# A change to a kernel

A Trainium2 kernel in raw Bass. Each change is traced through the code before it is run; then its result is given, and at the end why.

## The inputs

From the reference program:

~~~python
kernel_name = 'mk_prb_d2_jaxref_r8_7497d0'
~~~

The reference program's inputs, by name, type and shape:

~~~text
L0_attn_x: float32 [1, 2048, 128]
L0_attn_wq: float32 [1024, 128]
L0_attn_w_kv_down: float32 [64, 128]
L0_attn_w_k_up: float32 [1024, 64]
L0_attn_w_v_up: float32 [1024, 64]
L0_attn_wo: float32 [128, 1024]
L0_ffn_weight: float32 [128, 128]
L0_ffn_ln_gamma: float32 [128]
L0_ffn_ln_beta: float32 [128]
L1_attn_q_weight: float32 [128, 16, 8]
L1_attn_v_weight: float32 [128, 16, 8]
L1_attn_out_w: float32 [128, 128]
L1_attn_out_b: float32 [128]
L1_ffn_cn_w1: float32 [128, 128]
L1_ffn_cn_b1: float32 [128]
L1_ffn_cn_w2: float32 [128, 64]
L1_ffn_cn_b2: float32 [64]
L1_ffn_cn_w3: float32 [64, 32]
L1_ffn_cn_b3: float32 [32]
L1_ffn_cn_w4: float32 [32, 1]
L1_ffn_cn_b4: float32 [1]
L1_ffn_gc_w1: float32 [128, 64]
L1_ffn_gc_b1: float32 [64]
L1_ffn_gc_w2: float32 [64, 32]
L1_ffn_gc_b2: float32 [32]
L1_ffn_gc_w3: float32 [32, 1]
L1_ffn_gc_b3: float32 [1]
L1_ffn_adaptive_range: float32 [1]
~~~

## The kernel

This version passes the check below. Parts that the changes do not touch are left out, as marked.

~~~python
from contextlib import ExitStack
import concourse.bass as bass
from concourse import mybir
F32 = mybir.dt.float32
BF16 = mybir.dt.bfloat16
F16 = mybir.dt.float16
I32 = mybir.dt.int32
ALU = mybir.AluOpType
ACT = mybir.ActivationFunctionType
AX = mybir.AxisListType
P = 128
S = 2048
D = 128
H = 16
HD = 64
L = 64
PAIRS = H // 2
CH = 512
NCH = S // CH
NT = S // P
UNITS = sum((4 * c + 4) // 2 for c in range(NCH))
LAG = 2
HIGH_LAG = 4
PBUF = 4
MSHIFT = 2048.0
NEG = -1.0e30
LN_EPS, FFN_EPS, EPS, QB = 1e-5, 1e-3, 1e-5, 128.0
UNIT = [(c, k) for c in range(NCH) for k in range(0, 4 * c + 4, 2)]
CHUNK_END = {u: c for u, (c, k) in enumerate(UNIT) if k == 4 * c + 2}
PIECES = [(t, k, min(CH, (t + 1) * P - k)) for t in range(NT) for k in range(0, (t + 1) * P, CH)]
MAX_SLOTS = range(2, 16)
PER_SLOT = 3
ROPES = 4 * NCH
def works_of_slot(w, rope, max_b, max_a):
    e, u = divmod(w, UNITS)
    before, after = [], []
    if rope and w < ROPES:
        before.append(("rope", w))
    if (max_b, max_a)[e] and u in MAX_SLOTS:
        n = (u - MAX_SLOTS[0]) * PER_SLOT
        before += [("max", p) for p in range(n, min(n + PER_SLOT, len(PIECES)))]
    if (max_b, max_a)[e] and u == MAX_SLOTS[-1] + 1:
        before.append(("mrow", 0))
    for lag, kind in ((1, "sum"), (2, "out")):
        v = w - lag
        if v >= 0 and v % UNITS in CHUNK_END:
            after.append((kind, (v // UNITS) * NCH + CHUNK_END[v % UNITS]))
    return before, after
def plan(first, rope, max_b, max_a):
    n, slots = first, []
    for w in range(2 * UNITS):
        before, after = works_of_slot(w, rope, max_b, max_a)
        if w == 2 * UNITS - 1:
            after += [("sum", 2 * NCH - 1), ("out", 2 * NCH - 1)]
        before = [(kind, a, n + j) for j, (kind, a) in enumerate(before)]
        n += len(before)
        after = [(kind, a, n + j) for j, (kind, a) in enumerate(after)]
        n += len(after)
        slots.append((before, after))
    return slots, n
PROLOGUE_WORKS = [("rope", r) for r in range(ROPES)] + [("max", p) for p in range(len(PIECES))] + [("mrow", 0)]
BODY, _end = plan(len(PROLOGUE_WORKS), True, True, True)
PER_PAIR = _end - len(PROLOGUE_WORKS)
assert PER_PAIR % 2 == 0
LAST, _ = plan(len(PROLOGUE_WORKS), False, True, False)
MAXES = len(PIECES)
def build(nc, x, wqT, wqpT, wkT, wkpT, wv, woT, mats, cols, rows, cosT, sinT, out):
    with ExitStack() as ctx:
        def sb(name, shape, dt=F32):
            return ctx.enter_context(nc.sbuf_tensor(name, shape, dt))
        def ps(name, shape):
            return ctx.enter_context(nc.psum_tensor(name, shape, F32))
        def sem(name):
            return ctx.enter_context(nc.semaphore(name))
        ST = ps("ST", [P, 2, 2, CH])
        WK = ps("WK", [P, 2, CH])
        OU = ps("OU", [P, CH])
        RS = ps("RS", [P, CH])
        X = sb("X", [P, NT, D])
        XN = sb("XN", [P, NT, D])
        ACC = sb("ACC", [P, NT, D])
        XNT = sb("XNT", [P, S])
        XH = sb("XH", [P, S], F16)
        XL = sb("XL", [P, S], F16)
        LT = sb("LT", [P, S], F16)
        LS = sb("LS", [P, NT, 2, L], F16)
        COS = sb("COS", [P, S])
        SIN = sb("SIN", [P, S])
        WQH = sb("WQH", [P, 2, H * HD], F16)
        WQL = sb("WQL", [P, 2, H * HD], F16)
        WKH = sb("WKH", [P, 2, H * HD], F16)
        WKL = sb("WKL", [P, 2, H * HD], F16)
        GG = sb("GG", [P, H * D])
        MA = sb("MA", [P, mats.shape[1]])
        CO = sb("CO", [P, cols.shape[1]])
        RW = sb("RW", [1, rows.shape[1]])
        QS = sb("QS", [P, 2, S], F16)
        QM = sb("QM", [HD + 2, 2, S], F16)
        KK = sb("KK", [P, 2, S], F16)
        KL = sb("KL", [HD + 2, 2, S], F16)
        SG = sb("SG", [P, 4, S], F16)
        RA = sb("RA", [P, 2, CH])
        RB = sb("RB", [P, 2, CH])
        PR = sb("PR", [P, PBUF, 2, CH])
        PL = sb("PL", [P, PBUF, 2, CH], F16)
        OS = sb("OS", [P, 2, CH])
        RSS = sb("RSS", [P, 2, CH])
        RL = sb("RL", [P, 2, 4])
        MP = sb("MP", [P, NT, 4])
        NM = sb("NM", [P, NT])
        MM = sb("MM", [P, 2, NT], F16)
        MT = sb("MT", [2 * NT, P], F16)
        ST6 = sb("ST6", [P, NT, 6])
        MV = sb("MV", [P, NT, 2])
        SD = sb("SD", [P, NT])
        RD = sb("RD", [P, NT])
        AM = sb("AM", [P, 4])
        AMG = sb("AMG", [P, 4])
        EX = sb("EX", [P, 4])
        IV = sb("IV", [P, 4])
        SC = sb("SC", [P, 8])
        TC = sb("TC", [P, 16])
        ONE = sb("ONE", [P, 32], BF16)
        IDB = sb("IDB", [P, P], BF16)
        IDH = sb("IDH", [P, P], F16)
        MK = sb("MK", [P, 2, P], BF16)
        SEL = sb("SEL", [P, 1])
        EPSC = sb("EPSC", [P, 2])
        WT = sb("WT", [P, 2 * D])
        RAW = PR[:, :, :, :].rearrange("p b j n -> p (b j n)")
        WQ = RAW[:, 0:2 * H * HD].rearrange("p (a n) -> p a n", a=2)
        WKU = RAW[:, 2 * H * HD:4 * H * HD].rearrange("p (a n) -> p a n", a=2)
        WV = QS[0:HD, :, :].bitcast(F32).rearrange("p s n -> p (s n)").rearrange("p (h a l) -> p h a l", h=H, a=2)
        WO = KK[0:HD, :, :].bitcast(F32).rearrange("p s n -> p (s n)").rearrange("p (h m) -> p h m", h=H)
        Z = SG[:, 0:2, :].bitcast(F32).rearrange("p a n -> p (a n)").rearrange("p (t d) -> p t d", d=D)
        ZT = XNT
        PH = PR[:, :, :, :].bitcast(BF16).rearrange("p b j (n two) -> p b j n two", two=2)[:, :, :, :, 1]
        def mat(n, rows_=P, cols_=D):
            return MA[0:rows_, n * D:n * D + cols_]
# ... lines 140 to 158 left out
        rope_ready, max_ready, mrow_ready = sem("rope_ready"), sem("max_ready"), sem("mrow_ready")
        sum_ready, out_ready = sem("sum_ready"), sem("out_ready")
        rope_copied, rope_product, rope_summed = sem("rope_copied"), sem("rope_product"), sem("rope_summed")
        high_ready, low_ready = sem("high_ready"), sem("low_ready")
        stacked = [sem("slot0_stacked"), sem("slot1_stacked")]
        piece_done, mneg_ready, mparts_ready = sem("piece_done"), sem("mneg_ready"), sem("mparts_ready")
        mt_copied, mrow_stacked = sem("mt_copied"), sem("mrow_stacked")
        scores_ready, probs_ready, low_probs = sem("scores_ready"), sem("probs_ready"), sem("low_probs")
        unit_summed, chunk_copied = sem("unit_summed"), sem("chunk_copied")
        rl_ready, acc_ready = sem("rl_ready"), sem("acc_ready")
# ... lines 169 to 174 left out
        block = ctx.enter_context(nc.Block())
        def bank_of(n):
            return n % 2
        def bank_read(kind, a, e, i):
            if kind == "rope":
                return rope_copied, i * ROPES + a + 1
            if kind == "max":
                return piece_done, i * (2 * MAXES) + (e + 1) * MAXES + a + 1
            if kind == "mrow":
                return mt_copied, i * 2 + e + 2
            if kind == "sum":
                return rl_ready, i * (2 * NCH) + a + 1
            return acc_ready, i * (2 * NCH) + NCH + a + 1
        @block.sync
        def _(sp):
            sp.dma_start(X[:, :, :], x.rearrange("(t p) d -> p t d", p=P)).then_inc(x_in, 16)
            sp.dma_start(MA[:, :], mats).then_inc(m_in, 16)
            sp.dma_start(CO[:, :], cols).then_inc(m_in, 16)
            sp.dma_start(RW[:, :], rows).then_inc(m_in, 16)
            sp.dma_start(WQ[:, 0, :], wqT).then_inc(w_in, 16)
            sp.dma_start(WQ[:, 1, :], wqpT).then_inc(w_in, 16)
            for half in range(2):
                sp.dma_start(WKU[half * L:half * L + L, 0, :], wkT).then_inc(w_in, 16)
                sp.dma_start(WKU[half * L:half * L + L, 1, :], wkpT).then_inc(w_in, 16)
            sp.dma_start(COS[:, :], cosT).then_inc(t_in, 16)
            sp.dma_start(SIN[:, :], sinT).then_inc(t_in, 16)
            for half in range(2):
                sp.dma_start(WV[:, :, half, :], wv.rearrange("(h d) l -> d h l", d=HD)).then_inc(g_in, 16)
            sp.dma_start(WO[:, :, :], woT.rearrange("(h d) m -> d h m", d=HD)).then_inc(g_in, 16)
            def stack(slot, i):
                q0 = slot * HD
                for dst, part in ((QS[0:HD, slot, :], 0), (QS[HD:P, slot, :], 1), (QM[0:HD, slot, :], 0),
                                  (KK[0:HD, slot, :], 2), (KK[HD:P, slot, :], 2), (KL[0:HD, slot, :], 3)):
                    sp.dma_start(dst, SG[q0:q0 + HD, part, :]).then_inc(stacked[slot], 16)
            def mrows(slot, h):
                sp.wait_ge(mt_copied, h + 1)
                for j in range(2):
                    sp.dma_start(QM[HD + j:HD + j + 1, slot, :], MT[j * NT:(j + 1) * NT, :])\
                        .then_inc(mrow_stacked, 16)
            sp.wait_ge(low_ready, 2 * NCH)
            sp.wait_ge(high_ready, 2 * NCH)
            stack(0, 0)
            stack(1, 0)
            mrows(0, 0)
            def pair(i, more):
                mrows(1, i * 2 + 1)
                if more:
                    sp.wait_ge(low_ready, i * (2 * NCH) + 4 * NCH)
                    sp.wait_ge(high_ready, i * (2 * NCH) + 4 * NCH)
                    sp.wait_ge(scores_ready, i * (2 * UNITS) + UNITS)
                    stack(0, i)
                    mrows(0, i * 2 + 2)
                    sp.wait_ge(scores_ready, i * (2 * UNITS) + 2 * UNITS)
                    stack(1, i)
            with sp.Fori(0, PAIRS - 1) as i:
                pair(i, True)
            pair(PAIRS - 1, False)
            for c in range(NCH):
                sp.wait_ge(y_done, c + 1)
                sp.dma_start(out.rearrange("(t p) d -> p t d", p=P)[:, 4 * c:4 * c + 4, :],
                             X[:, 4 * c:4 * c + 4, :]).then_inc(stored, 16)
            sp.wait_ge(stored, 16 * NCH)
        @block.tensor
        def _(pe):
# ... lines 239 to 285 left out
            def rope(r, n, pair_):
                kind, c, swapped = r // (2 * NCH), r // 2 % NCH, r % 2
                bank = WK[:, bank_of(n), :]
                cs = slice(c * CH, (c + 1) * CH)
                def w(t):
                    return t[:, swapped, 0:P] if isinstance(pair_, int) and pair_ == 0 else t[:, swapped, bass.ds(pair_ * P, P)]
                if kind == 0:
                    pe.matmul(bank, w(WQH), XH[:, cs], start=True, stop=False)
                    pe.matmul(bank, w(WQH), XL[:, cs], start=False, stop=False)
                    mm = pe.matmul(bank, w(WQL), XH[:, cs], start=False, stop=True)
                else:
                    pe.matmul(bank, w(WKH), LT[:, cs], start=True, stop=False)
                    mm = pe.matmul(bank, w(WKL), LT[:, cs], start=False, stop=True)
                mm.then_inc(rope_ready, 1)
            def max_piece(p, n, slot):
                t, k, w = PIECES[p]
                bank = WK[:, bank_of(n), 0:w]
                diagonal = k + w == (t + 1) * P
                mm = pe.matmul(bank, QS[:, slot, t * P:(t + 1) * P], KK[:, slot, k:k + w],
                               start=True, stop=not diagonal)
                if diagonal:
                    mm = pe.matmul(WK[:, bank_of(n), w - P:w], IDB[:, :], MK[:, 0, :], start=False, stop=True)
                mm.then_inc(max_ready, 1)
            def mrow(n, h):
                pe.wait_ge(mparts_ready, h + 1)
                pe.transpose(WK[:, bank_of(n), :].bitcast(F16)[0:2 * NT, 0:P],
                             MM[:, :, :].rearrange("p a t -> p (a t)"), IDH[:, :]).then_inc(mrow_ready, 1)
            def scores(g):
                slot, (c, k0) = g // UNITS % 2, UNIT[g % UNITS]
                for j in range(2):
                    k = k0 + j
                    n0 = max(0, k - 4 * c) * P
                    bank = ST[:, g % 2, j, n0:CH]
                    q = slice(c * CH + n0, (c + 1) * CH)
                    diagonal = k >= 4 * c
                    pe.matmul(bank, KK[:, slot, k * P:(k + 1) * P], QS[:, slot, q], start=True, stop=False)
                    mm = pe.matmul(bank, KL[:, slot, k * P:(k + 1) * P], QM[:, slot, q],
                                   start=False, stop=not diagonal)
                    if diagonal:
                        mm = pe.matmul(ST[:, g % 2, j, n0:n0 + P], IDB[:, :], MK[:, 1, :],
                                       start=False, stop=True)
                mm.then_inc(scores_ready, 1)
            def values(g):
                c, k0 = UNIT[g % UNITS]
                b = g % PBUF
                n0 = [max(0, k0 + j - 4 * c) * P for j in range(2)]
                for j in range(2):
                    pe.matmul(OU[:, n0[j]:CH], LS[:, k0 + j, :, :].rearrange("p a l -> p (a l)"),
                              PH[:, b, j, n0[j]:CH], start=(k0 + j == 0), stop=False, skip_group_check=True)
                for j in range(2):
                    pe.matmul(OU[HD * j:HD * j + HD, n0[j]:CH], LS[:, k0 + j, 0, :], PL[:, b, j, n0[j]:CH],
                              start=False, stop=(k0 == 4 * c + 2), skip_group_check=True)
                for j in range(2):
                    row = 0 if c == 0 else 64 * j
                    for part, src in enumerate((PH, PL)):
                        mm = pe.matmul(RS[row + 32 * part:row + 32 * part + 32, n0[j]:CH], ONE[:, :],
                                       src[:, b, j, n0[j]:CH], start=(k0 == 0 and (j == 0 or c > 0)),
                                       stop=(k0 == 4 * c + 2), skip_group_check=True)
                mm.then_inc(unit_summed, 1)
            def sums(ch, n):
                for t in range(4):
                    rows_ = HD if ch % NCH == 0 else P
                    mm = pe.matmul(WK[:, bank_of(n), t:t + 1], RSS[0:rows_, ch % 2, t * P:(t + 1) * P],
                                   SEL[0:rows_, :], start=True, stop=True, skip_group_check=True)
                mm.then_inc(sum_ready, 1)
            def outs(ch, n, i):
                e = ch // NCH
                g = (GG[:, bass.ds(i * (2 * D) + e * D, D)] if not isinstance(i, int)
                     else GG[:, (2 * i + e) * D:(2 * i + e + 1) * D])
                for t in range(4):
                    mm = pe.matmul(WK[:, bank_of(n), t * P:(t + 1) * P], OS[:, ch % 2, t * P:(t + 1) * P], g,
                                   start=True, stop=True, skip_group_check=True)
                mm.then_inc(out_ready, 1)
            def pair(i, slots, more):
                units = i * (2 * UNITS)
                used = []
                def take_bank(kind, a, e):
                    if len(used) < 2:
                        pe.wait_ge(acc_ready, i * (2 * NCH) + NCH)
                        pe.wait_ge(mt_copied, i * 2 + 1)
                    else:
                        pe.wait_ge(*bank_read(*used[-2], i))
                    used.append((kind, a, e))
                for w, (before, after) in enumerate(slots):
                    e = w // UNITS
                    for kind, a, n in before:
                        take_bank(kind, a, e)
                        if kind == "rope":
                            rope(a, n, i + 1)
                        elif kind == "mrow":
                            mrow(n, i * 2 + e + 1)
                        else:
                            if a == 0:
                                pe.wait_ge(stacked[1 - e], i * 96 + 96 * (e + 1))
                            max_piece(a, n, 1 - e)
                    g = w + LAG
                    if g < 2 * UNITS or more:
                        if g % UNITS == 0:
                            pe.wait_ge(mrow_stacked, i * 64 + 32 * (g // UNITS) + 32)
                        pe.wait_ge(probs_ready, units + g - 1)
                        scores(g)
                    c, k0 = UNIT[w % UNITS]
                    if w == 0:
                        pe.wait_ge(acc_ready, i * (2 * NCH) + NCH)
                    elif k0 == 0:
                        pe.wait_ge(chunk_copied, i * (2 * NCH) + e * NCH + c)
                    pe.wait_ge(low_probs, units + w + 1)
                    values(w)
                    for kind, a, n in after:
                        take_bank(kind, a, e)
                        pe.wait_ge(chunk_copied, i * (2 * NCH) + a + 1)
                        if kind == "sum":
                            sums(a, n)
                        else:
                            outs(a, n, i)
            for n, (kind, a) in enumerate(PROLOGUE_WORKS):
                if n >= 2:
                    was, b = PROLOGUE_WORKS[n - 2]
                    pe.wait_ge(rope_product if was == "rope" else piece_done, b + 1)
                if kind == "rope":
                    rope(a, n, 0)
                elif kind == "max":
                    if a == 0:
                        pe.wait_ge(stacked[0], 96)
                    max_piece(a, n, 0)
                else:
                    mrow(n, 0)
            pe.wait_ge(mrow_stacked, 32)
            for g in range(LAG):
                scores(g)
            with pe.Fori(0, PAIRS - 1) as i:
                pair(i, BODY, True)
            pair(PAIRS - 1, LAST, False)
            pe.wait_ge(chunk_copied, H * NCH)
            pe.matmul(OU[:, 0:D], mat(V1), mat(Q1), start=True, stop=True).then_inc(m1_ready, 1)
            pe.wait_ge(m1_copied, 1)
            pe.matmul(OU[:, 0:D], WT[:, 0:D], mat(WO1T), start=True, stop=True).then_inc(m1_ready, 1)
# ... lines 423 to 471 left out
        def _(v):
            chain = [0]
            def link(ins):
                chain[0] += 1
                ins.then_inc(dve, 1)
                v.wait_ge(dve, chain[0])
# ... lines 478 to 490 left out
            v.memset(MP[:, :, :], -3.0e38)
            v.memset(KL[HD:HD + 2, :, :], MSHIFT)
# ... lines 493 to 586 left out
            def max_of(p, n, h):
                t, k, w = PIECES[p]
                v.wait_ge(max_ready, h * MAXES + p + 1)
                v.tensor_reduce(MP[:, t, k // CH:k // CH + 1], WK[:, bank_of(n), 0:w], AX.X, ALU.max)\
                    .then_inc(piece_done, 1)
            def mparts(h):
                v.wait_ge(piece_done, h * MAXES + MAXES)
                v.tensor_reduce(NM[:, :], MP[:, :, :], AX.X, ALU.max).then_inc(mneg_ready, 1)
                v.wait_ge(mneg_ready, h * 2 + 1)
                v.tensor_scalar(MM[:, 0, :], NM[:, :], -1.0 / MSHIFT, None, ALU.mult).then_inc(mneg_ready, 1)
                v.wait_ge(mneg_ready, h * 2 + 2)
                v.scalar_tensor_tensor(out=MM[:, 1, :], in0=NM[:, :], scalar=-1.0 / MSHIFT, in1=MM[:, 0, :],
                                       op0=ALU.mult, op1=ALU.subtract).then_inc(mparts_ready, 1)
            def mrow_copy(n, h):
                v.wait_ge(mrow_ready, h + 1)
                v.tensor_copy(MT[:, :], WK[:, bank_of(n), :].bitcast(F16)[0:2 * NT, 0:P])\
                    .then_inc(mt_copied, 1)
            def low_of(g, units):
                c, k0 = UNIT[g % UNITS]
                b = g % PBUF
                v.wait_ge(probs_ready, units + g + 1)
                if k0 < 4 * c:
                    last = v.tensor_tensor(PL[:, b, :, :], PR[:, b, :, :], PH[:, b, :, :], ALU.subtract)
                else:
                    for j in range(2):
                        n0 = (k0 + j - 4 * c) * P
                        last = v.tensor_tensor(PL[:, b, j, n0:CH], PR[:, b, j, n0:CH], PH[:, b, j, n0:CH],
                                               ALU.subtract)
                last.then_inc(low_probs, 1)
            def recip(ch, n, chunks):
                v.wait_ge(sum_ready, chunks + ch + 1)
                v.reciprocal(RL[:, ch % 2, :], WK[:, bank_of(n), 0:4]).then_inc(rl_ready, 1)
            def add_out(ch, n, chunks):
                c = ch % NCH
                v.wait_ge(out_ready, chunks + ch + 1)
                v.wait_ge(rl_ready, chunks + ch + 1)
                v.wait_ge(acc_ready, chunks + ch + NCH)
                for t in range(4):
                    a = ACC[:, 4 * c + t, :]
                    last = v.scalar_tensor_tensor(out=a, in0=WK[:, bank_of(n), t * P:(t + 1) * P],
                                                  scalar=RL[:, ch % 2, t:t + 1], in1=a,
                                                  op0=ALU.mult, op1=ALU.add)
                last.then_inc(acc_ready, 1)
            def works(items, i, e):
                h = i * 2 + e + 1
                for kind, a, n in items:
                    if kind == "max":
                        if a == 0:
                            v.wait_ge(mneg_ready, h * 2)
                        max_of(a, n, h)
                        if a == MAXES - 1:
                            v.wait_ge(mrow_ready, h)
                            mparts(h)
                    elif kind == "mrow":
                        v.wait_ge(mrow_stacked, h * 32)
                        mrow_copy(n, h)
                    elif kind == "sum":
                        recip(a, n, i * (2 * NCH))
                    elif kind == "out":
                        add_out(a, n, i * (2 * NCH))
            def pair(i, slots):
                for w, (before, after) in enumerate(slots):
                    low_of(w, i * (2 * UNITS))
                    works(before, i, w // UNITS)
                    works(after, i, w // UNITS)
            for n, (kind, a) in enumerate(PROLOGUE_WORKS):
                if kind == "rope":
# ... lines 654 to 657 left out
                    v.tensor_tensor(RB[:, swapped, :], WK[:, bank_of(n), :],
                                    (COS, SIN)[swapped][:, c * CH:(c + 1) * CH], ALU.mult)\
                        .then_inc(rope_product, 1)
                elif kind == "max":
                    max_of(a, n, 0)
                    if a == MAXES - 1:
                        mparts(0)
                else:
                    mrow_copy(n, 0)
            with v.Fori(0, PAIRS - 1) as i:
                pair(i, BODY)
            pair(PAIRS - 1, LAST)
            v.wait_ge(acc_ready, H * NCH + 4)
            for t in range(NT):
                last = v.bn_stats(ST6[:, t, :], ACC[:, t, :])
# ... lines 673 to 710 left out
        def _(act):
# ... lines 712 to 725 left out
            def high(k, n):
                kind, c = divmod(k, NCH)
                act.wait_ge(rope_summed, n + 1)
                act.activation(SG[:, 2 * kind, c * CH:(c + 1) * CH], RB[:, 0, :], ACT.Copy).then_inc(high_ready, 1)
            def probs(g, units):
                c, k0 = UNIT[g % UNITS]
                act.wait_ge(scores_ready, units + g + 1)
                act.wait_ge(unit_summed, units + g + 1)
                if k0 < 4 * c:
                    last = act.activation(PR[:, g % PBUF, :, :], ST[:, g % 2, :, :], ACT.Exp, scale=SC[:, 0:1])
                else:
                    for j in range(2):
                        n0 = (k0 + j - 4 * c) * P
                        last = act.activation(PR[:, g % PBUF, j, n0:CH], ST[:, g % 2, j, n0:CH], ACT.Exp,
                                              scale=SC[:, 0:1])
                last.then_inc(probs_ready, 1)
            def copy_chunk(ch, w, i):
                act.wait_ge(unit_summed, i * (2 * UNITS) + PBUF + w + 1)
                if ch >= 2:
                    act.wait_ge(out_ready, i * (2 * NCH) + ch - 1)
                else:
                    act.wait_ge(acc_ready, i * (2 * NCH) + NCH)
                rows_ = HD if ch % NCH == 0 else P
                act.activation(RSS[0:rows_, ch % 2, :], RS[0:rows_, :], ACT.Copy)
                act.activation(OS[:, ch % 2, :], OU[:, :], ACT.Copy).then_inc(chunk_copied, 1)
            def rope_copy(r, n, i):
                act.wait_ge(rope_ready, i * ROPES + ROPES + r + 1)
                act.wait_ge(rope_product, i * ROPES + ROPES + r - 1)
                act.activation(RA[:, r % 2, :], WK[:, bank_of(n), :], ACT.Copy).then_inc(rope_copied, 1)
            def pair(i, slots, more):
                for w, (before, after) in enumerate(slots):
                    if more and w >= HIGH_LAG and w % 2 == 0 and (w - HIGH_LAG) // 2 < 2 * NCH:
                        k = (w - HIGH_LAG) // 2
                        if k == 0:
                            act.wait_ge(stacked[0], i * 96 + 96)
                            act.wait_ge(stacked[1], i * 96 + 96)
                        high(k, i * (2 * NCH) + 2 * NCH + k)
                    for kind, a, n in before:
                        if kind == "rope":
                            rope_copy(a, n, i)
                    if w + LAG < 2 * UNITS or more:
                        probs(w + LAG, i * (2 * UNITS))
                    if w % UNITS in CHUNK_END:
                        copy_chunk(w // UNITS * NCH + CHUNK_END[w % UNITS], w, i)
# ... lines 770 to 811 left out
            def rotated(k):
                kind, c = divmod(k, NCH)
                return 2 * kind, slice(c * CH, (c + 1) * CH)
            def add(k, n):
                pool.wait_ge(rope_product, n * 2 + 2)
                pool.tensor_tensor(RB[:, 0, :], RB[:, 0, :], RB[:, 1, :], ALU.add).then_inc(rope_summed, 1)
# ... lines 818 to 853 left out
def kernel(**inputs):
# ... lines 855 to 859 left out
    def swapped(w):
        return w.reshape(H, 2, HD // 2, -1)[:, ::-1].reshape(H * HD, -1)
# ... lines 862 to 866 left out
    def every(v, n=P):
        return np.broadcast_to(v.reshape(1, -1), (n, v.size))
# ... lines 869 to 892 left out
    args = {k: nc.dram_tensor(k, a.shape, mb.dt.from_np(a.dtype), kind="ExternalInput").ap()
            for k, a in arrays.items()}
    args["out"] = nc.dram_tensor("out", (S, D), F32, kind="ExternalOutput").ap()
# ... lines 896 to 899 left out
~~~

## The check

Each version is built for the chip and then run in the instruction-level simulator with its race detector on. The run must end, and the outputs must be finite and agree with the reference within bounds. A version can fail by a data race, a semaphore race, a deadlock, NaN or inf, wrong values, a read of memory that it has not written, or a refusal by the build. The simulator fills memory that was never written with NaN and refuses most reads of bytes that still belong to an earlier tile.

## Change 1, to the kernel above

~~~diff
--- before.py
+++ after.py
@@ -28,42 +28,49 @@
 UNIT = [(c, k) for c in range(NCH) for k in range(0, 4 * c + 4, 2)]
 CHUNK_END = {u: c for u, (c, k) in enumerate(UNIT) if k == 4 * c + 2}
 PIECES = [(t, k, min(CH, (t + 1) * P - k)) for t in range(NT) for k in range(0, (t + 1) * P, CH)]
-MAX_SLOTS = range(2, 16)
-PER_SLOT = 3
+MAXES = len(PIECES)
+PER_SLOT = 2
+AHEAD = 12
 ROPES = 4 * NCH
-def works_of_slot(w, rope, max_b, max_a):
-    e, u = divmod(w, UNITS)
-    before, after = [], []
-    if rope and w < ROPES:
-        before.append(("rope", w))
-    if (max_b, max_a)[e] and u in MAX_SLOTS:
-        n = (u - MAX_SLOTS[0]) * PER_SLOT
-        before += [("max", p) for p in range(n, min(n + PER_SLOT, len(PIECES)))]
-    if (max_b, max_a)[e] and u == MAX_SLOTS[-1] + 1:
-        before.append(("mrow", 0))
+ROPE_FIRST = 2
+SLOTS = 2 * UNITS
+CHUNK_MAXED = {max(p for p, (t, _, _) in enumerate(PIECES) if t // 4 == c): c for c in range(NCH)}
+def works_of_slot(w, more):
+    def pieces(w):
+        e, p = divmod((w + AHEAD) * PER_SLOT, MAXES)
+        return [(e, p + j) for j in range(PER_SLOT)] if e < 2 or more else []
+    first, second, last = [], [], []
+    for e, p in pieces(w - 1):
+        if p in CHUNK_MAXED:
+            first.append(("mrow", CHUNK_MAXED[p], e))
+    for (e, p), place in zip(pieces(w), (first, second)):
+        place.append(("max", p, e))
+    if more and 0 <= w - ROPE_FIRST < ROPES:
+        second.append(("rope", w - ROPE_FIRST, 2))
     for lag, kind in ((1, "sum"), (2, "out")):
-        v = w - lag
-        if v >= 0 and v % UNITS in CHUNK_END:
-            after.append((kind, (v // UNITS) * NCH + CHUNK_END[v % UNITS]))
-    return before, after
-def plan(first, rope, max_b, max_a):
+        e, u = divmod(w - lag, UNITS)
+        if e >= 0 and u in CHUNK_END:
+            last.append((kind, CHUNK_END[u], e))
+    if w == SLOTS - 1:
+        last += [("sum", NCH - 1, 1), ("out", NCH - 1, 1)]
+    return first, second, last
+def plan(first, more):
     n, slots = first, []
-    for w in range(2 * UNITS):
-        before, after = works_of_slot(w, rope, max_b, max_a)
-        if w == 2 * UNITS - 1:
-            after += [("sum", 2 * NCH - 1), ("out", 2 * NCH - 1)]
-        before = [(kind, a, n + j) for j, (kind, a) in enumerate(before)]
-        n += len(before)
-        after = [(kind, a, n + j) for j, (kind, a) in enumerate(after)]
-        n += len(after)
-        slots.append((before, after))
+    for w in range(SLOTS):
+        places = []
+        for place in works_of_slot(w, more):
+            places.append([(*use, n + j) for j, use in enumerate(place)])
+            n += len(place)
+        slots.append(places)
     return slots, n
-PROLOGUE_WORKS = [("rope", r) for r in range(ROPES)] + [("max", p) for p in range(len(PIECES))] + [("mrow", 0)]
-BODY, _end = plan(len(PROLOGUE_WORKS), True, True, True)
-PER_PAIR = _end - len(PROLOGUE_WORKS)
+PROLOGUE = [("rope", r) for r in range(ROPES)]
+for _p in range(AHEAD * PER_SLOT):
+    PROLOGUE += [("max", _p)] + ([("mrow", CHUNK_MAXED[_p])] if _p in CHUNK_MAXED else [])
+PROLOGUE.pop()
+BODY, _end = plan(len(PROLOGUE), True)
+PER_PAIR = _end - len(PROLOGUE)
 assert PER_PAIR % 2 == 0
-LAST, _ = plan(len(PROLOGUE_WORKS), False, True, False)
-MAXES = len(PIECES)
+LAST, _ = plan(len(PROLOGUE), False)
 def build(nc, x, wqT, wqpT, wkT, wkpT, wv, woT, mats, cols, rows, cosT, sinT, out):
     with ExitStack() as ctx:
         def sb(name, shape, dt=F32):
@@ -95,9 +102,9 @@
         CO = sb("CO", [P, cols.shape[1]])
         RW = sb("RW", [1, rows.shape[1]])
         QS = sb("QS", [P, 2, S], F16)
-        QM = sb("QM", [HD + 2, 2, S], F16)
+        QM = sb("QM", [HD + 1, 2, S], F16)
         KK = sb("KK", [P, 2, S], F16)
-        KL = sb("KL", [HD + 2, 2, S], F16)
+        KL = sb("KL", [HD + 1, 2, S], F16)
         SG = sb("SG", [P, 4, S], F16)
         RA = sb("RA", [P, 2, CH])
         RB = sb("RB", [P, 2, CH])
@@ -108,8 +115,8 @@
         RL = sb("RL", [P, 2, 4])
         MP = sb("MP", [P, NT, 4])
         NM = sb("NM", [P, NT])
-        MM = sb("MM", [P, 2, NT], F16)
-        MT = sb("MT", [2 * NT, P], F16)
+        MM = sb("MM", [P, 2, 4], F16)
+        MT = sb("MT", [4, 2, P], F16)
         ST6 = sb("ST6", [P, NT, 6])
         MV = sb("MV", [P, NT, 2])
         SD = sb("SD", [P, NT])
@@ -162,7 +169,7 @@
         high_ready, low_ready = sem("high_ready"), sem("low_ready")
         stacked = [sem("slot0_stacked"), sem("slot1_stacked")]
         piece_done, mneg_ready, mparts_ready = sem("piece_done"), sem("mneg_ready"), sem("mparts_ready")
-        mt_copied, mrow_stacked = sem("mt_copied"), sem("mrow_stacked")
+        mt_copied, mrow_stacked = sem("mt_copied"), [sem("mrow_stacked0"), sem("mrow_stacked1")]
         scores_ready, probs_ready, low_probs = sem("scores_ready"), sem("probs_ready"), sem("low_probs")
         unit_summed, chunk_copied = sem("unit_summed"), sem("chunk_copied")
         rl_ready, acc_ready = sem("rl_ready"), sem("acc_ready")
@@ -179,12 +186,11 @@
             if kind == "rope":
                 return rope_copied, i * ROPES + a + 1
             if kind == "max":
-                return piece_done, i * (2 * MAXES) + (e + 1) * MAXES + a + 1
+                return piece_done, i * (2 * MAXES) + e * MAXES + a + 1
+            chunks = i * (2 * NCH) + e * NCH + a
             if kind == "mrow":
-                return mt_copied, i * 2 + e + 2
-            if kind == "sum":
-                return rl_ready, i * (2 * NCH) + a + 1
-            return acc_ready, i * (2 * NCH) + NCH + a + 1
+                return mt_copied, chunks + 1
+            return (rl_ready, chunks + 1) if kind == "sum" else (acc_ready, chunks + NCH + 1)
         @block.sync
         def _(sp):
             sp.dma_start(X[:, :, :], x.rearrange("(t p) d -> p t d", p=P)).then_inc(x_in, 16)
@@ -201,31 +207,33 @@
             for half in range(2):
                 sp.dma_start(WV[:, :, half, :], wv.rearrange("(h d) l -> d h l", d=HD)).then_inc(g_in, 16)
             sp.dma_start(WO[:, :, :], woT.rearrange("(h d) m -> d h m", d=HD)).then_inc(g_in, 16)
-            def stack(slot, i):
+            def stack(slot):
                 q0 = slot * HD
                 for dst, part in ((QS[0:HD, slot, :], 0), (QS[HD:P, slot, :], 1), (QM[0:HD, slot, :], 0),
                                   (KK[0:HD, slot, :], 2), (KK[HD:P, slot, :], 2), (KL[0:HD, slot, :], 3)):
                     sp.dma_start(dst, SG[q0:q0 + HD, part, :]).then_inc(stacked[slot], 16)
-            def mrows(slot, h):
-                sp.wait_ge(mt_copied, h + 1)
-                for j in range(2):
-                    sp.dma_start(QM[HD + j:HD + j + 1, slot, :], MT[j * NT:(j + 1) * NT, :])\
-                        .then_inc(mrow_stacked, 16)
+            def mrow(i, e, c):
+                sp.wait_ge(mt_copied, i * (2 * NCH) + e * NCH + c + 1)
+                sp.dma_start(QM[HD:HD + 1, e % 2, c * CH:(c + 1) * CH], MT[:, c % 2, :]).then_inc(mrow_stacked[c % 2], 16)
             sp.wait_ge(low_ready, 2 * NCH)
             sp.wait_ge(high_ready, 2 * NCH)
-            stack(0, 0)
-            stack(1, 0)
-            mrows(0, 0)
+            stack(0)
+            stack(1)
+            mrow(0, 0, 0)
+            mrow(0, 0, 1)
             def pair(i, more):
-                mrows(1, i * 2 + 1)
+                for e, c in ((0, 2), (0, 3), (1, 0), (1, 1)):
+                    mrow(i, e, c)
                 if more:
                     sp.wait_ge(low_ready, i * (2 * NCH) + 4 * NCH)
                     sp.wait_ge(high_ready, i * (2 * NCH) + 4 * NCH)
-                    sp.wait_ge(scores_ready, i * (2 * UNITS) + UNITS)
-                    stack(0, i)
-                    mrows(0, i * 2 + 2)
-                    sp.wait_ge(scores_ready, i * (2 * UNITS) + 2 * UNITS)
-                    stack(1, i)
+                    sp.wait_ge(scores_ready, i * SLOTS + UNITS)
+                    stack(0)
+                for e, c in ((1, 2), (1, 3)) + (((2, 0), (2, 1)) if more else ()):
+                    mrow(i, e, c)
+                if more:
+                    sp.wait_ge(scores_ready, i * SLOTS + SLOTS)
+                    stack(1)
             with sp.Fori(0, PAIRS - 1) as i:
                 pair(i, True)
             pair(PAIRS - 1, False)
@@ -306,14 +314,13 @@
                 if diagonal:
                     mm = pe.matmul(WK[:, bank_of(n), w - P:w], IDB[:, :], MK[:, 0, :], start=False, stop=True)
                 mm.then_inc(max_ready, 1)
-            def mrow(n, h):
-                pe.wait_ge(mparts_ready, h + 1)
-                pe.transpose(WK[:, bank_of(n), :].bitcast(F16)[0:2 * NT, 0:P],
-                             MM[:, :, :].rearrange("p a t -> p (a t)"), IDH[:, :]).then_inc(mrow_ready, 1)
-            def scores(g):
+            def mrow(c, n, chunks):
+                pe.wait_ge(mparts_ready, chunks + 1)
+                pe.transpose(WK[:, bank_of(n), :].bitcast(F16)[0:4, 0:P], MM[:, c % 2, :], IDH[:, :])\
+                    .then_inc(mrow_ready, 1)
+            def scores(g, j):
                 slot, (c, k0) = g // UNITS % 2, UNIT[g % UNITS]
-                for j in range(2):
-                    k = k0 + j
+                for k in (k0 + j,):
                     n0 = max(0, k - 4 * c) * P
                     bank = ST[:, g % 2, j, n0:CH]
                     q = slice(c * CH + n0, (c + 1) * CH)
@@ -324,7 +331,8 @@
                     if diagonal:
                         mm = pe.matmul(ST[:, g % 2, j, n0:n0 + P], IDB[:, :], MK[:, 1, :],
                                        start=False, stop=True)
-                mm.then_inc(scores_ready, 1)
+                if j == 1:
+                    mm.then_inc(scores_ready, 1)
             def values(g):
                 c, k0 = UNIT[g % UNITS]
                 b = g % PBUF
@@ -342,48 +350,59 @@
                                        src[:, b, j, n0[j]:CH], start=(k0 == 0 and (j == 0 or c > 0)),
                                        stop=(k0 == 4 * c + 2), skip_group_check=True)
                 mm.then_inc(unit_summed, 1)
-            def sums(ch, n):
+            def sums(e, c, n):
+                rows_ = HD if c == 0 else P
                 for t in range(4):
-                    rows_ = HD if ch % NCH == 0 else P
-                    mm = pe.matmul(WK[:, bank_of(n), t:t + 1], RSS[0:rows_, ch % 2, t * P:(t + 1) * P],
+                    mm = pe.matmul(WK[:, bank_of(n), t:t + 1], RSS[0:rows_, c % 2, t * P:(t + 1) * P],
                                    SEL[0:rows_, :], start=True, stop=True, skip_group_check=True)
                 mm.then_inc(sum_ready, 1)
-            def outs(ch, n, i):
-                e = ch // NCH
+            def outs(e, c, n, i):
                 g = (GG[:, bass.ds(i * (2 * D) + e * D, D)] if not isinstance(i, int)
                      else GG[:, (2 * i + e) * D:(2 * i + e + 1) * D])
                 for t in range(4):
-                    mm = pe.matmul(WK[:, bank_of(n), t * P:(t + 1) * P], OS[:, ch % 2, t * P:(t + 1) * P], g,
+                    mm = pe.matmul(WK[:, bank_of(n), t * P:(t + 1) * P], OS[:, c % 2, t * P:(t + 1) * P], g,
                                    start=True, stop=True, skip_group_check=True)
                 mm.then_inc(out_ready, 1)
             def pair(i, slots, more):
-                units = i * (2 * UNITS)
+                units = i * SLOTS
                 used = []
-                def take_bank(kind, a, e):
+                def work(kind, a, e, n):
                     if len(used) < 2:
                         pe.wait_ge(acc_ready, i * (2 * NCH) + NCH)
-                        pe.wait_ge(mt_copied, i * 2 + 1)
+                        pe.wait_ge(piece_done, i * (2 * MAXES) + AHEAD * PER_SLOT)
                     else:
                         pe.wait_ge(*bank_read(*used[-2], i))
                     used.append((kind, a, e))
-                for w, (before, after) in enumerate(slots):
+                    if kind == "rope":
+                        rope(a, n, i + 1)
+                    elif kind == "mrow":
+                        mrow(a, n, i * (2 * NCH) + e * NCH + a)
+                    elif kind == "max":
+                        if a == 0:
+                            pe.wait_ge(stacked[e % 2], i * 96 + 96 * (e // 2 + 1))
+                        max_piece(a, n, e % 2)
+                    else:
+                        pe.wait_ge(chunk_copied, i * (2 * NCH) + e * NCH + a + 1)
+                        if kind == "sum":
+                            sums(e, a, n)
+                        else:
+                            outs(e, a, n, i)
+                for w, (first, second, last) in enumerate(slots):
                     e = w // UNITS
-                    for kind, a, n in before:
-                        take_bank(kind, a, e)
-                        if kind == "rope":
-                            rope(a, n, i + 1)
-                        elif kind == "mrow":
-                            mrow(n, i * 2 + e + 1)
-                        else:
-                            if a == 0:
-                                pe.wait_ge(stacked[1 - e], i * 96 + 96 * (e + 1))
-                            max_piece(a, n, 1 - e)
                     g = w + LAG
-                    if g < 2 * UNITS or more:
-                        if g % UNITS == 0:
-                            pe.wait_ge(mrow_stacked, i * 64 + 32 * (g // UNITS) + 32)
+                    made = g < SLOTS or more
+                    for use in first:
+                        work(*use)
+                    if made:
+                        c, k0 = UNIT[g % UNITS]
+                        if k0 == 0:
+                            pe.wait_ge(mrow_stacked[c % 2], i * 64 + 32 * (g // UNITS) + 16 * (c // 2) + 16)
                         pe.wait_ge(probs_ready, units + g - 1)
-                        scores(g)
+                        scores(g, 0)
+                    for use in second:
+                        work(*use)
+                    if made:
+                        scores(g, 1)
                     c, k0 = UNIT[w % UNITS]
                     if w == 0:
                         pe.wait_ge(acc_ready, i * (2 * NCH) + NCH)
@@ -391,17 +410,12 @@
                         pe.wait_ge(chunk_copied, i * (2 * NCH) + e * NCH + c)
                     pe.wait_ge(low_probs, units + w + 1)
                     values(w)
-                    for kind, a, n in after:
-                        take_bank(kind, a, e)
-                        pe.wait_ge(chunk_copied, i * (2 * NCH) + a + 1)
-                        if kind == "sum":
-                            sums(a, n)
-                        else:
-                            outs(a, n, i)
-            for n, (kind, a) in enumerate(PROLOGUE_WORKS):
+                    for use in last:
+                        work(*use)
+            for n, (kind, a) in enumerate(PROLOGUE):
                 if n >= 2:
-                    was, b = PROLOGUE_WORKS[n - 2]
-                    pe.wait_ge(rope_product if was == "rope" else piece_done, b + 1)
+                    was, b = PROLOGUE[n - 2]
+                    pe.wait_ge({"rope": rope_product, "max": piece_done, "mrow": mt_copied}[was], b + 1)
                 if kind == "rope":
                     rope(a, n, 0)
                 elif kind == "max":
@@ -409,10 +423,11 @@
                         pe.wait_ge(stacked[0], 96)
                     max_piece(a, n, 0)
                 else:
-                    mrow(n, 0)
-            pe.wait_ge(mrow_stacked, 32)
+                    mrow(a, n, a)
+            pe.wait_ge(mrow_stacked[0], 16)
             for g in range(LAG):
-                scores(g)
+                scores(g, 0)
+                scores(g, 1)
             with pe.Fori(0, PAIRS - 1) as i:
                 pair(i, BODY, True)
             pair(PAIRS - 1, LAST, False)
@@ -488,8 +503,7 @@
             v.memset(EPSC[:, 1:2], FFN_EPS)
             v.memset(ONE[:, :], 1.0)
             v.memset(SEL[:, :], 0.0)
-            v.memset(MP[:, :, :], -3.0e38)
-            v.memset(KL[HD:HD + 2, :, :], MSHIFT)
+            v.memset(KL[HD:HD + 1, :, :], MSHIFT)
             link(v.memset(RSS[:, :, :], 0.0))
             for q in range(4):
                 last = v.memset(SEL[32 * q:32 * q + 1, :], 1.0)
@@ -589,18 +603,21 @@
                 v.wait_ge(max_ready, h * MAXES + p + 1)
                 v.tensor_reduce(MP[:, t, k // CH:k // CH + 1], WK[:, bank_of(n), 0:w], AX.X, ALU.max)\
                     .then_inc(piece_done, 1)
-            def mparts(h):
-                v.wait_ge(piece_done, h * MAXES + MAXES)
-                v.tensor_reduce(NM[:, :], MP[:, :, :], AX.X, ALU.max).then_inc(mneg_ready, 1)
-                v.wait_ge(mneg_ready, h * 2 + 1)
-                v.tensor_scalar(MM[:, 0, :], NM[:, :], -1.0 / MSHIFT, None, ALU.mult).then_inc(mneg_ready, 1)
-                v.wait_ge(mneg_ready, h * 2 + 2)
-                v.scalar_tensor_tensor(out=MM[:, 1, :], in0=NM[:, :], scalar=-1.0 / MSHIFT, in1=MM[:, 0, :],
-                                       op0=ALU.mult, op1=ALU.subtract).then_inc(mparts_ready, 1)
-            def mrow_copy(n, h):
-                v.wait_ge(mrow_ready, h + 1)
-                v.tensor_copy(MT[:, :], WK[:, bank_of(n), :].bitcast(F16)[0:2 * NT, 0:P])\
-                    .then_inc(mt_copied, 1)
+            def mneg(c, i, e):
+                chunks = i * (2 * NCH) + e * NCH + c
+                v.wait_ge(piece_done, (i * (2 * MAXES) + e * MAXES) + max(p for p, d in CHUNK_MAXED.items() if d == c) + 1)
+                best = MP[:, 4 * c:4 * c + 4, 0]
+                if c:
+                    v.tensor_reduce(NM[:, 4 * c:4 * c + 4], MP[:, 4 * c:4 * c + 4, 0:c + 1], AX.X, ALU.max)\
+                        .then_inc(mneg_ready, 1)
+                    best = NM[:, 4 * c:4 * c + 4]
+                    v.wait_ge(mneg_ready, i * (2 * NCH - 2) + e * (NCH - 1) + c)
+                if not (isinstance(i, int) and i == 0 and e == 0 and c < 2):
+                    v.wait_ge(mrow_ready, chunks - 1)
+                v.tensor_scalar(MM[:, c % 2, :], best, -1.0 / MSHIFT, None, ALU.mult).then_inc(mparts_ready, 1)
+            def mrow_copy(c, n, chunks):
+                v.wait_ge(mrow_ready, chunks + 1)
+                v.tensor_copy(MT[:, c % 2, :], WK[:, bank_of(n), :].bitcast(F16)[0:4, 0:P]).then_inc(mt_copied, 1)
             def low_of(g, units):
                 c, k0 = UNIT[g % UNITS]
                 b = g % PBUF
@@ -613,43 +630,44 @@
                         last = v.tensor_tensor(PL[:, b, j, n0:CH], PR[:, b, j, n0:CH], PH[:, b, j, n0:CH],
                                                ALU.subtract)
                 last.then_inc(low_probs, 1)
-            def recip(ch, n, chunks):
-                v.wait_ge(sum_ready, chunks + ch + 1)
-                v.reciprocal(RL[:, ch % 2, :], WK[:, bank_of(n), 0:4]).then_inc(rl_ready, 1)
-            def add_out(ch, n, chunks):
-                c = ch % NCH
-                v.wait_ge(out_ready, chunks + ch + 1)
-                v.wait_ge(rl_ready, chunks + ch + 1)
-                v.wait_ge(acc_ready, chunks + ch + NCH)
+            def recip(c, n, chunks):
+                v.wait_ge(sum_ready, chunks + 1)
+                v.reciprocal(RL[:, c % 2, :], WK[:, bank_of(n), 0:4]).then_inc(rl_ready, 1)
+            def add_out(c, n, chunks):
+                v.wait_ge(out_ready, chunks + 1)
+                v.wait_ge(rl_ready, chunks + 1)
+                v.wait_ge(acc_ready, chunks + NCH)
                 for t in range(4):
                     a = ACC[:, 4 * c + t, :]
                     last = v.scalar_tensor_tensor(out=a, in0=WK[:, bank_of(n), t * P:(t + 1) * P],
-                                                  scalar=RL[:, ch % 2, t:t + 1], in1=a,
+                                                  scalar=RL[:, c % 2, t:t + 1], in1=a,
                                                   op0=ALU.mult, op1=ALU.add)
                 last.then_inc(acc_ready, 1)
-            def works(items, i, e):
-                h = i * 2 + e + 1
-                for kind, a, n in items:
+            def works(uses, i):
+                for kind, a, e, n in uses:
+                    h = i * 2 + e
+                    chunks = i * (2 * NCH) + e * NCH + a
                     if kind == "max":
-                        if a == 0:
-                            v.wait_ge(mneg_ready, h * 2)
+                        t, k, _ = PIECES[a]
+                        if k == 0 and t % 4 == 0:
+                            v.wait_ge(mparts_ready, i * (2 * NCH) + e * NCH + t // 4)
                         max_of(a, n, h)
-                        if a == MAXES - 1:
-                            v.wait_ge(mrow_ready, h)
-                            mparts(h)
+                        if a in CHUNK_MAXED:
+                            mneg(CHUNK_MAXED[a], i, e)
                     elif kind == "mrow":
-                        v.wait_ge(mrow_stacked, h * 32)
-                        mrow_copy(n, h)
+                        v.wait_ge(mrow_stacked[a % 2], i * 64 + 32 * e + 16 * (a // 2))
+                        mrow_copy(a, n, chunks)
                     elif kind == "sum":
-                        recip(a, n, i * (2 * NCH))
+                        recip(a, n, chunks)
                     elif kind == "out":
-                        add_out(a, n, i * (2 * NCH))
+                        add_out(a, n, chunks)
             def pair(i, slots):
-                for w, (before, after) in enumerate(slots):
-                    low_of(w, i * (2 * UNITS))
-                    works(before, i, w // UNITS)
-                    works(after, i, w // UNITS)
-            for n, (kind, a) in enumerate(PROLOGUE_WORKS):
+                for w, (first, second, last) in enumerate(slots):
+                    low_of(w, i * SLOTS)
+                    works(first, i)
+                    works(second, i)
+                    works(last, i)
+            for n, (kind, a) in enumerate(PROLOGUE):
                 if kind == "rope":
                     r, c, swapped = a, a // 2 % NCH, a % 2
                     v.wait_ge(rope_ready, r + 1)
@@ -660,10 +678,10 @@
                         .then_inc(rope_product, 1)
                 elif kind == "max":
                     max_of(a, n, 0)
-                    if a == MAXES - 1:
-                        mparts(0)
+                    if a in CHUNK_MAXED:
+                        mneg(CHUNK_MAXED[a], 0, 0)
                 else:
-                    mrow_copy(n, 0)
+                    mrow_copy(a, n, a)
             with v.Fori(0, PAIRS - 1) as i:
                 pair(i, BODY)
             pair(PAIRS - 1, LAST)
@@ -739,34 +757,35 @@
                         last = act.activation(PR[:, g % PBUF, j, n0:CH], ST[:, g % 2, j, n0:CH], ACT.Exp,
                                               scale=SC[:, 0:1])
                 last.then_inc(probs_ready, 1)
-            def copy_chunk(ch, w, i):
-                act.wait_ge(unit_summed, i * (2 * UNITS) + PBUF + w + 1)
-                if ch >= 2:
-                    act.wait_ge(out_ready, i * (2 * NCH) + ch - 1)
+            def copy_chunk(e, c, w, i):
+                act.wait_ge(unit_summed, i * SLOTS + PBUF + w + 1)
+                if e == 0 and c < 2:
+                    act.wait_ge(acc_ready, i * (2 * NCH) + NCH)
                 else:
-                    act.wait_ge(acc_ready, i * (2 * NCH) + NCH)
-                rows_ = HD if ch % NCH == 0 else P
-                act.activation(RSS[0:rows_, ch % 2, :], RS[0:rows_, :], ACT.Copy)
-                act.activation(OS[:, ch % 2, :], OU[:, :], ACT.Copy).then_inc(chunk_copied, 1)
+                    act.wait_ge(out_ready, i * (2 * NCH) + e * NCH + c - 1)
+                rows_ = HD if c == 0 else P
+                act.activation(RSS[0:rows_, c % 2, :], RS[0:rows_, :], ACT.Copy)
+                act.activation(OS[:, c % 2, :], OU[:, :], ACT.Copy).then_inc(chunk_copied, 1)
             def rope_copy(r, n, i):
                 act.wait_ge(rope_ready, i * ROPES + ROPES + r + 1)
                 act.wait_ge(rope_product, i * ROPES + ROPES + r - 1)
                 act.activation(RA[:, r % 2, :], WK[:, bank_of(n), :], ACT.Copy).then_inc(rope_copied, 1)
             def pair(i, slots, more):
-                for w, (before, after) in enumerate(slots):
-                    if more and w >= HIGH_LAG and w % 2 == 0 and (w - HIGH_LAG) // 2 < 2 * NCH:
-                        k = (w - HIGH_LAG) // 2
+                for w, (first, second, last) in enumerate(slots):
+                    k, odd = divmod(w - ROPE_FIRST - HIGH_LAG, 2)
+                    if more and not odd and 0 <= k < 2 * NCH:
                         if k == 0:
                             act.wait_ge(stacked[0], i * 96 + 96)
                             act.wait_ge(stacked[1], i * 96 + 96)
                         high(k, i * (2 * NCH) + 2 * NCH + k)
-                    for kind, a, n in before:
+                    for kind, a, e, n in second:
                         if kind == "rope":
                             rope_copy(a, n, i)
-                    if w + LAG < 2 * UNITS or more:
-                        probs(w + LAG, i * (2 * UNITS))
-                    if w % UNITS in CHUNK_END:
-                        copy_chunk(w // UNITS * NCH + CHUNK_END[w % UNITS], w, i)
+                    if w + LAG < SLOTS or more:
+                        probs(w + LAG, i * SLOTS)
+                    e, u = divmod(w, UNITS)
+                    if u in CHUNK_END:
+                        copy_chunk(e, CHUNK_END[u], w, i)
             for k in range(2 * NCH):
                 high(k, k)
             for g in range(LAG):
~~~

### Trace

1. The hunks in order.
- Schedule constants: two max pieces per slot, run 12 slots ahead; ropes start at slot 2; each slot is `first, second, last`; one mrow per 512-query chunk.
- QM and KL lose one row; MM becomes [P,2,4], MT becomes [4,2,P]; `mrow_stacked` splits by chunk parity.
- `bank_read` counts are recomputed. SP gets `mrow(i,e,c)` and reordered stacks.
- PE: `mrow`, `scores(g, j)`, `work`, prologue waits.
- DVE: the MP memset goes; `mneg` and a wait on `mparts_ready` come in; `mrow_copy` and its wait on `mrow_stacked` go per chunk.
- ACT: `copy_chunk` takes (e,c); `high` shifts by ROPE_FIRST.

2. Schedule numbers. UNITS=20, SLOTS=40, MAXES=4·1+4·2+4·3+4·4=40. CHUNK_MAXED={3:0, 11:1, 23:2, 39:3}. The prologue has 16 ropes, pieces 0..23, and mrows 0 and 1 (the third is popped), so 42 works. Body slot 0 has pieces(-1)=(0,22),(0,23), so `first` starts with mrow 2 of e=0, then piece 24. Piece 39 of e=0 is in slot 7, e=1 starts in slot 8, e=2 in slot 28, and slot 39 ends with e=2 pieces 22,23. That is the prologue's state for the next pair. The mrows fall in slots 0, 8, 10, 14, 20, 28, 30 and 34. Total 80+8+16+8+8=120, even, so bank parity holds under a register `i`.

3. Are WK banks reused only after the read? Inside a pair, PE waits on `bank_read(*used[-2], i)`: max gives 80i+40e+a+1, mrow gives 8i+4e+a+1, and rope gives 16i+a+1. All match one increment per use. The first two uses of a pair wait on acc_ready 8i+4 and piece_done 80i+24. The prologue's last two uses are pieces 22,23 (count 24). A later pair follows sum and out of (1,3); `add_out` itself waits for `rl_ready`, so acc_ready 8i+4 covers both reads. In the prologue an mrow bank waits on `mt_copied` b+1. Every reuse has a wait.

4. MP without its memset: is an unwritten column read? Chunk c reads columns 0:c+1 of t=4c..4c+3, and PIECES writes exactly c+1 pieces for those t. For c=0 only column 0 is read. `piece_done` is awaited to the chunk's last piece. Nothing unwritten is touched.

5. Overwriting MP and NM by the next head. At a chunk's first piece DVE waits for mparts_ready 8i+4e+c; the previous head's same chunk is counted at 8i+4(e-1)+c+1, which is lower. For slot 0 of pair 0 the value is 3, and the prologue issued mneg 0, 1 and 2. `mneg_ready` has three increments per head, and the wait 6i+3e+c agrees for c=1..3.

6. MM[c%2]. Its writer waits for mrow_ready ≥ chunks-1, so transpose chunks-2 has finished; PE waits for mparts_ready chunks+1 before reading. The prologue's c=2 waits for 1, and transpose 0 is already ahead on PE. Global chunks 0 and 1 skip the wait and have no predecessor.

7. MT[c%2] and the split semaphore. Each parity gets two 16-counts per head. The copy of (e,a) waits for 64i+32e+16(a//2), that is all earlier DMAs of that parity. Hence at most one DMA per parity semaphore is in flight, and the Trainium skill's DMA page on sharing a semaphore between in-flight DMAs raises no ambiguity. PE waits for 16 more than that before a chunk's first scores: g=0 gives 16, g=6 gives 32, g=20 gives 48, all matching. Both sides of the DMA hold 512 f16, four rows of 128 in order t, p.

8. Can the row DMA overwrite QM[HD] while older scores read it? (2,0) and (2,1) write slot 0 after SP waited for scores_ready 40i+20. (0,2) and (0,3) of the next pair come later still. Slot-1 rows in the next pair come after SP waited for 40i+40. `stack(0)` follows scores_ready 40i+20 (PE slot 17), and e=0 pieces ended in PE slot 7; the TensorE page states that matmuls complete in program order. `stack(1)` follows the score count of slot 37, with e=1 pieces ended in slot 27. Pieces of e=1 wait for stacked[1] 96(i+1), and e=2 for stacked[0] 96(i+2).

9. Deadlock through SP? Row (1,2) sits behind low_ready and high_ready 8i+16, scores 40i+20 and `stack(0)`. Its consumer is g=26, PE slot 24. ACT issues high(7) in slot 20, rope 15 is in slot 17, and scores 19 in slot 17. DVE's copy of (1,2) in slot 20 waits only for (1,0), which SP issued before blocking. The copy of (2,0) in slot 30 waits for (1,2). Row (0,3), made in slot 8, serves PE slot 10; (1,3), slot 28, serves slot 30; (2,0), slot 30, serves slot 38. The Pool lines producing low_ready are partly left out; their printed semaphores keep 16 ropes per pair.

10. Inside a slot: a rope in `second` waits for that slot's even piece. DVE reaches it after low_of(w), whose probs ACT issued in slot w-2. values(w) needs low_probs w+1, which DVE issues before any work of slot w. PE's mrow needs mneg from DVE's previous slot. No cycle appears. In slot 39, sum needs ACT's copy_chunk, which follows probs(41); scores 41 are issued earlier in PE slot 39, and unit_summed 42 means values(37).

11. ST banks: the wait for probs_ready units+g-1 precedes scores(g,0) and covers both j. Half 0 closes its accumulation group in its own bank before `second` writes WK, and half 1 opens and closes its group in its own bank after `second`. The increment on j=1 covers j=0 by in-order completion.

12. ACT's copy_chunk: 8i+4e+c-1 equals the old ch-1, and c%2 equals ch%2 since NCH is even. high(k) runs in slot 6+2k while rope 2k+1 is in slot 3+2k, the same distance as before.

13. Does one f16 part of the maximum change values? The row holds -m rounded to f16 over 2048, multiplied by an exact 2048. The rounded shift is the same for every key of a query, so it cancels between OU and RS. The relative error of 2^-11 in m moves the exponent only slightly, with no overflow for ordinary scores.

14. Operand legality. The transpose reads f16 MM [128,4] and writes f16 [4,128] with unit step, an even run and an aligned start, which the PSUM page permits. DVE reads f16 from PSUM, also permitted. KL's memset starts at partition 64. K=65 matches in KL and QM.

15. LAST: pieces stop after slot 27, mrow (1,3) is in slot 28, and SP issues six rows in total. Counts close.

16. No fault is found. The riskiest new access is the DMA into QM[HD] for the next head while the slot is shared; `sp.wait_ge(scores_ready, i * SLOTS + UNITS)` and the SLOTS wait close it. Residual doubt lies in the left-out Pool lines and in the builder's view of the four-row transpose. The forecast is a pass.

Verdict before the run: it passes the check (chance of passing: 86 in 100).

### Result

The version passed the check.

## Why change 1 passed

A near version failed with a semaphore race:

~~~text
SemaphoreRace: PE (I-414) waits for semaphore $146 mrow_stacked >= 16, which can be met by SP (I-82) (incremented it to 16) and also by SP (I-84) (incremented it to 32): on hardware the wait may pass after either.
~~~

From that version to this one:

~~~diff
--- before.py
+++ after.py
@@ -170,5 +170,5 @@
         stacked = [sem("slot0_stacked"), sem("slot1_stacked")]
         piece_done, mneg_ready, mparts_ready = sem("piece_done"), sem("mneg_ready"), sem("mparts_ready")
-        mt_copied, mrow_stacked = sem("mt_copied"), sem("mrow_stacked")
+        mt_copied, mrow_stacked = sem("mt_copied"), [sem("mrow_stacked0"), sem("mrow_stacked1")]
         scores_ready, probs_ready, low_probs = sem("scores_ready"), sem("probs_ready"), sem("low_probs")
         unit_summed, chunk_copied = sem("unit_summed"), sem("chunk_copied")
@@ -215,5 +215,5 @@
             def mrow(i, e, c):
                 sp.wait_ge(mt_copied, i * (2 * NCH) + e * NCH + c + 1)
-                sp.dma_start(QM[HD:HD + 1, e % 2, c * CH:(c + 1) * CH], MT[:, c % 2, :]).then_inc(mrow_stacked, 16)
+                sp.dma_start(QM[HD:HD + 1, e % 2, c * CH:(c + 1) * CH], MT[:, c % 2, :]).then_inc(mrow_stacked[c % 2], 16)
             sp.wait_ge(low_ready, 2 * NCH)
             sp.wait_ge(high_ready, 2 * NCH)
@@ -397,5 +397,5 @@
                         c, k0 = UNIT[g % UNITS]
                         if k0 == 0:
-                            pe.wait_ge(mrow_stacked, i * (32 * NCH) + 16 * (g // UNITS * NCH + c + 1))
+                            pe.wait_ge(mrow_stacked[c % 2], i * 64 + 32 * (g // UNITS) + 16 * (c // 2) + 16)
                         pe.wait_ge(probs_ready, units + g - 1)
                         scores(g, 0)
@@ -425,5 +425,5 @@
                 else:
                     mrow(a, n, a)
-            pe.wait_ge(mrow_stacked, 16)
+            pe.wait_ge(mrow_stacked[0], 16)
             for g in range(LAG):
                 scores(g, 0)
@@ -656,5 +656,5 @@
                             mneg(CHUNK_MAXED[a], i, e)
                     elif kind == "mrow":
-                        v.wait_ge(mrow_stacked, i * (32 * NCH) + 16 * (e * NCH + a - 1))
+                        v.wait_ge(mrow_stacked[a % 2], i * 64 + 32 * e + 16 * (a // 2))
                         mrow_copy(a, n, chunks)
                     elif kind == "sum":
~~~

The easiest break was the wait for the maxima rows. SP issues `mrow(0, 0, 0)` and `mrow(0, 0, 1)` one after the other, and nothing makes the second wait for the first DMA to land.

In the near version both incremented one `mrow_stacked`, and PE waited `pe.wait_ge(mrow_stacked, 16)` before its first scores. The message says that this wait can be met by SP (I-82) or SP (I-84); these are likely the rows of chunks 0 and 1. The Trainium skill's DMA page gives the chip's side: two DMAs in flight on one semaphore can fill the count between them, so 16 may not mean that row 0 is in QM.

Here `.then_inc(mrow_stacked[c % 2], 16)` puts neighbouring chunks on different semaphores. Within one parity, DVE runs `v.wait_ge(mrow_stacked[a % 2], i * 64 + 32 * e + 16 * (a // 2))` before `mrow_copy`, and SP issues that row only after `mt_copied`. So each parity has at most one row DMA in flight. The waits count exactly: g=0 needs 16 on parity 0, g=2 needs 16 on parity 1, g=6 needs 32 on parity 0, and g=20 needs 48.

The trace in hindsight. The forecast was right. Step 7 decided it: it names one DMA in flight per parity and cites the rule that the near version broke. Step 16 ranks another access, the reuse of QM[HD], as riskiest; the near run points to the row semaphore.

One wording is false. Step 9 says the copy of (1,2) "waits only for (1,0)"; `mrow_copy` also has `v.wait_ge(mrow_ready, chunks + 1)`. PE's transpose in slot 20 supplies it, so no cycle follows. These counts hold on recount: 42 prologue works, 120 per pair, mrows in slots 0, 8, 10, 14, 20, 28, 30, 34.

Step 13 guesses at "ordinary scores"; step 9 leans on left-out Pool lines. The pass settles both for this check, and the builder's acceptance of the four-row transpose.

To carry over. When one DMA is split into several smaller ones that a consumer awaits one by one, check that no two DMAs on the same semaphore can be in flight together. Otherwise a count of 16 need not mean that the first has landed.
